# A change to a kernel

A Trainium2 kernel in Tile. Each change is traced through the code before it is run; then its result is given, and at the end why.

## The inputs

The reference program's inputs, by name, type and shape:

~~~text
x: float32 [1, 4096, 512]
ctx_1024: float32 [1, 3202, 512]
g_xattn: float32 [1]
g_ffn: float32 [1]
L0_xattn_w_sim: float32 [1536]
L0_xattn_b_sim: float32 [1]
L0_xattn_W_qv: float32 [2048, 512]
L0_xattn_b_qv: float32 [512]
L0_ffn_w_router: float32 [512, 8]
L0_ffn_b_router: float32 [8]
L0_ffn_w1: float32 [8, 512, 2048]
L0_ffn_b1: float32 [8, 2048]
L0_ffn_w2: float32 [8, 2048, 512]
L0_ffn_b2: float32 [8, 512]
~~~

## The kernel

This version passes the check below. Parts that the changes do not touch are left out, as marked.

~~~python
from contextlib import ExitStack
import concourse.bass as bass
from concourse import mybir, bass_isa
from concourse.masks import make_identity, make_upper_triangular
F32 = mybir.dt.float32
I32 = mybir.dt.int32
AF = mybir.ActivationFunctionType
ALU = mybir.AluOpType
AX = mybir.AxisListType
PSUM = bass.MemoryType.PSUM
DRAM = bass.MemoryType.DRAM
P = 128
EPS = 1e-5
EXP_FLOOR = -87.33654
def gated_layer(ctx, tc, x, x_t, ctxt, ctxt_t, ctxt_c, ctxt_r, g_xattn, g_ffn, w_sim, w_sim_r, b_sim, W_qv, W_qv_t, b_qv, b_qv_c, w_router, b_router, w1, b1, w2, b2, out):
    nc = tc.nc
    N, D = x.shape
    L = ctxt.shape[0]
    E, _, FF = w1.shape
    NT = N // P
    DC = D // P
    NF = FF // P
    CAP = max(1, int(1.25 * N / E))
    NST = CAP // P
    TG = 4 * P
    BW = D // 2 + E // 2
    B1 = D // 2 + E
    NG = N // TG
    assert NT * P == N and DC * P == D and NF * P == FF and NST * P == CAP and D == TG and L % 2 == 0 and NG * TG == N
    const = ctx.enter_context(tc.tile_pool(name="const", bufs=1))
    dram = ctx.enter_context(tc.tile_pool(name="dram", bufs=1, space=DRAM))
    ident = const.tile([P, P], F32, name="ident")
    make_identity(nc, ident)
    upper = const.tile([P, P], F32, name="upper")
    make_upper_triangular(nc, upper, val=1.0, diag=False)
    ones = const.tile([P, P], F32, name="ones")
    nc.vector.memset(ones, 1.0)
    neghalf = const.tile([P, 1], F32, name="neghalf")
    nc.gpsimd.memset(neghalf, -0.5)
    ws = const.tile([P, 3 * DC], F32, name="ws")
    nc.scalar.dma_start(ws, w_sim)
    NR = L % P
    wv = const.tile([P, 1 + NR, D], F32, name="wv")
    bsim = const.tile([P, 1], F32, name="bsim")
    nc.scalar.dma_start(bsim, b_sim.partition_broadcast(P))
    gx = const.tile([P, 1], F32, name="gx")
    nc.scalar.dma_start(gx, g_xattn.partition_broadcast(P))
    gf = const.tile([P, 1], F32, name="gf")
    nc.scalar.dma_start(gf, g_ffn.partition_broadcast(P))
    bqv = const.tile([P, D], F32, name="bqv")
# ... lines 51 to 53 left out
    qT_d = [dram.tile([P, DC, TG], F32, name=f"qT_d{g}", tag=f"qT_d{g}") for g in range(NG)]
    r_d = [dram.tile([P, 2, BW], F32, name=f"r_d{t}", tag=f"r_d{t}") for t in range(NT)]
    R = D + 4
    buf_d = dram.tile([E * CAP, R], F32, name="buf_d", tag="buf_d")
    hz = const.tile([P, NG, DC + 1], F32, name="hz")
    lmax = const.tile([P, NG], F32, name="lmax")
    hc = const.tile([P, DC], F32, name="hc")
    wrc = const.tile([P, DC, E], F32, name="wrc")
    nc.scalar.dma_start(wrc, w_router.rearrange("(c p) e -> p c e", p=P))
    we = const.tile([P, 4, DC, E], F32, name="we")
    sd = const.tile([P, NT], F32, name="sd")
    scales, normed = [], []
    def layernorm(sm, dst, src, t):
        st = sm.tile([P, 6], F32, name=f"st{t}", tag="st")
        with tc.issue_after(normed[-2]) if len(normed) > 1 else ExitStack():
            nc.vector.bn_stats(st, src)
        mv = sm.tile([P, 2], F32, name=f"mv{t}", tag="mv")
        nc.vector.bn_aggr(mv, st)
        rstd = sm.tile([P, 1], F32, name=f"rstd{t}", tag="rstd")
        ve = sm.tile([P, 1], F32, name=f"ve{t}", tag="ve")
# ... lines 74 to 80 left out
    def transposed(pool, src, name):
        ps = pool.tile([P, DC, P], F32, name=name, tag="tr")
        for c in range(DC):
            nc.tensor.transpose(ps[:, c, :], src[:, c * P : (c + 1) * P], ident)
        return ps
    NJ = L // (2 * P)
    LH = NJ * P
    LC = 2 * LH
    JH = NJ // 2
    PAIRS = [[j, j + 1] for j in range(0, NJ, 2)]
    assert NJ % 4 == 0 and LC + P + NR == L and 0 < NR <= 2
    with ExitStack() as s1:
        ee = s1.enter_context(tc.tile_pool(name="ee", bufs=1))
        kv = s1.enter_context(tc.tile_pool(name="kv", bufs=1))
        st = s1.enter_context(tc.tile_pool(name="st", bufs=5))
        sb = s1.enter_context(tc.tile_pool(name="sb1", bufs=1))
        sm = s1.enter_context(tc.tile_pool(name="sm1", bufs=2))
        ps_m = s1.enter_context(tc.tile_pool(name="ps_m1", bufs=6, space=PSUM))
        ps_tr = s1.enter_context(tc.tile_pool(name="ps_tr", bufs=2, space=PSUM))
        tt, ts, stt = nc.vector.tensor_tensor, nc.vector.tensor_scalar, nc.vector.scalar_tensor_tensor
        kt_d = [dram.tile([P, 7, 2, P], F32, name=f"kt_d{j}", tag=f"kt_d{j}") for j in range(NJ)]
        kc_d = dram.tile([P, 4, 2, P], F32, name="kc_d", tag="kc_d")
        KSLOT = {"1": 0, "2": 1, "7": 2, "4": 3, "5": 4, "6": 5, "3": 6}
        vs_d = [dram.tile([P, 4, JH, 256], F32, name=f"vs_d{i}", tag=f"vs_d{i}") for i in range(2)]
        vd_d = dram.tile([P, 256], F32, name="vd_d", tag="vd_d")
        wt_d = dram.tile([P, 8, DC, BW], F32, name="wt_d", tag="wt_d")
        bcol = kv.tile([P, DC], F32, name="bcol")
        nc.scalar.dma_start(bcol, b_qv_c)
        be = kv.tile([P, E], F32, name="be")
        E_t = []
        T_t = []
        def bank(name):
            return ps_m.tile([P, 2, 256], F32, name=name, tag="m")
        def diag_rows(dst, name, col):
            dg = sb.tile([P, 4, P], F32, name=f"dg{name}", tag="dg")
            tt(dg, ident.unsqueeze(1).to_broadcast([P, 4, P]), col.unsqueeze(2).to_broadcast([P, 4, P]), ALU.mult)
            return nc.tensor.matmul(dst, ones, dg.rearrange("p a b -> p (a b)"), start=True, stop=True)
        sw = kv.tile([P, 1 + NR], F32, name="sw")
        kr = kv.tile([P, NR], F32, name="kr")
        cr = kv.tile([P, DC, NR], F32, name="cr")
        nc.scalar.dma_start(cr, ctxt_r)
        live = {}
        queue = []
        mr_d = [dram.tile([2, 4, P], F32, name=f"mr_d{g}", tag=f"mr_d{g}") for g in range(NG)]
        eb_d = [dram.tile([1 + NR, 4, P], F32, name=f"eb_d{g}", tag=f"eb_d{g}") for g in range(NG)]
        def row_of(d):
            return d.flatten().partition_broadcast(P)
        def times_rows(q, dst, name):
            for k in range(1 + NR):
                junk = sb.tile([P, 4, P], F32, name=f"jq{name}_{k}", tag="dg").rearrange("p a b -> p (a b)")
                stt(junk, q, 1.0, wv[:, k, :], ALU.mult, ALU.mult, accum_out=dst[:, k : k + 1])
        def right_sums(g, qT, Qp):
            B11, B12, B21, B22 = (Qp[:, r : r + 2, c : c + 256] for r in (0, 2) for c in (0, 256))
            T1, T2, T4 = (sb.tile([P, 2, 256], F32, name=f"q{k}_{g}", tag=f"qt{k}") for k in (1, 2, 4))
            tt(T1, B12, B11, ALU.subtract)
            t2 = tt(T2, B22, T1, ALU.subtract)
            tt(B12, B22, B12, ALU.subtract)
            tt(T4, B21, T2, ALU.subtract)
            live[g] = {"qT": qT, "t2": t2, "B": {"1": B11, "6": T2, "7": B12, "5": T1, "2": B21, "4": T4, "3": B22}}
        def stage_a_first():
            qT = sb.tile([P, DC, TG], F32, name="qT0", tag="qT", bufs=2)
            Qp = sb.tile([P, DC, TG], F32, name="Qp0", tag="Qp")
            qs = []
            for t in range(4):
                q = sb.tile([P, D], F32, name=f"q{t}", tag="q" if t < 3 else "mb", bufs=3 if t < 3 else 1)
# ... lines 146 to 171 left out
        def left_rows(g, xw):
            tt(xw[:, :, 1:], xw[:, :, 1:], kr.unsqueeze(1).to_broadcast([P, 4, NR]), ALU.add)
            mr_ = sm.tile([P, 4], F32, name=f"mx{g}", tag="mxr")
            nc.vector.tensor_reduce(mr_, xw[:, :, 1:], AX.X, ALU.max)
            left[g] = xw, mr_
        def stage_a_rest(qs):
            w23 = sb.tile([P, 2, D], F32, name="w23", tag="vs", bufs=2)
            with tc.issue_after(queue[-1].ins):
                nc.sync.dma_start(w23.rearrange("p k d -> p (k d)"), w_sim_r[D:].partition_broadcast(P))
            for r in range(NR):
                junk = sb.tile([P, 4, P], F32, name=f"jk{r}", tag="dg").rearrange("p a b -> p (a b)")
# ... lines 183 to 185 left out
            xw = sm.tile([P, 4, 1 + NR], F32, name="xw0", tag="xw")
# ... lines 187 to 190 left out
            ps = ps_tr.tile([P, DC, P], F32, name="wrps", tag="tr")[:, 0, :E]
# ... lines 192 to 196 left out
            dg = sb.tile([P, 4, P], F32, name="dgb", tag="dg")
            for c in range(DC):
                ts(dg[:, c, :], ones, bcol[:, c : c + 1], None, ALU.mult)
            ps = ps_tr.tile([P, DC, P], F32, name="beps", tag="tr")[:, 0, :E]
# ... lines 201 to 203 left out
        def router_weights():
            parts = [[], [], [], []]
            a = sb.tile([P, DC, TG], F32, name="wq1", tag="hqT")
            parts[1].append((a, 0, D))
            a = sb.tile([P, 4, 2, BW], F32, name="wq2", tag="xr").rearrange("p a b c -> p (a b c)")[:, : DC * D]
            parts[2].append((a.rearrange("p (c f) -> p c f", c=DC), 0, D))
            for i, k in enumerate((2, 4)):
                parts[0].append((sb.tile([P, DC, 256], F32, name=f"wq0_{i}", tag=f"hs{k}"), i * 256, 256))
            for c in range(DC):
                t2 = ee.tile([P, 2, 256], F32, name=f"wq3_{c}", tag=f"T2{c}").rearrange("p a b -> p (a b)")
# ... lines 214 to 218 left out
            def products(ps, ks):
                for k in ks:
                    for a, f0, n in parts[k]:
                        for f in range(n // P):
                            for d in range(DC):
                                yield nc.tensor.matmul(
                                    ps[:, k, (f0 // P) + f, :], a[:, d, f * P : (f + 1) * P], wrc[:, d, :],
                                    start=k == ks[0] and f0 == 0 and f == 0 and d == 0, stop=d == DC - 1,
                                    skip_group_check=True,
                                )
            return products
        def behind(mm, products, n):
            for _ in range(n):
                with tc.issue_after(mm.ins):
                    mm = next(products, mm)
            return mm
        def stage_n(g):
            mv = sm.tile([P, 4, 2], F32, name=f"mv4_{g}", tag="mv4")
            xw = sm.tile([P, 4, 1 + NR], F32, name=f"xw{g}", tag="xw")
            mr = sm.tile([P, 2, 4], F32, name=f"mr{g}", tag="mr")
            mrb = sb.tile([P, 2, TG], F32, name=f"mrb{g}", tag="vc" if g > 1 else "hs1", bufs=2 if g > 1 else 1)
            for i in range(4):
                t = 4 * g + i
                q = sb.tile([P, D], F32, name=f"q{t}", tag="q", bufs=3)
                with tc.issue_after(queue[-1].ins):
                    nc.sync.dma_start(q, x[t * P : (t + 1) * P, :])
                st_ = sm.tile([P, 6], F32, name=f"st{t}", tag="st")
                nc.vector.bn_stats(st_, q)
                nc.vector.bn_aggr(mv[:, i, :], st_)
                times_rows(q, xw[:, i, :], t)
            ve = sm.tile([P, 4], F32, name=f"ve4_{g}", tag="ve4")
            nc.gpsimd.tensor_scalar(ve, mv[:, :, 1], EPS, None, ALU.add)
            nc.gpsimd.tensor_tensor(mr[:, 1, :], ve, neghalf.to_broadcast([P, 4]), ALU.pow)
            nc.gpsimd.tensor_copy(mr[:, 0, :], mv[:, :, 0])
            nc.gpsimd.dma_start(mr_d[g].rearrange("k i p -> p k i"), mr)
            nc.gpsimd.dma_start(mrb, row_of(mr_d[g]))
            nc.gpsimd.tensor_tensor(sd[:, 4 * g : 4 * g + 4], ve, mr[:, 1, :], ALU.mult)
            return mrb, mr, xw
        def stage_w(g, mr, xw):
            shape = [P, 4, 1 + NR]
            ms = sm.tile(shape, F32, name=f"ms{g}", tag="ms")
            tt(ms, mr[:, 0, :].unsqueeze(2).to_broadcast(shape), sw.unsqueeze(1).to_broadcast(shape), ALU.mult)
            tt(xw, xw, ms, ALU.subtract)
            tt(xw, xw, mr[:, 1, :].unsqueeze(2).to_broadcast(shape), ALU.mult)
            left_rows(g, xw)
        def load_queries(g):
            qT = sb.tile([P, DC, TG], F32, name=f"qT{g}", tag="qT", bufs=2)
            with tc.issue_after(queue[-1].ins):
                nc.sync.dma_start(qT, x_t[:, :, g * TG : (g + 1) * TG])
            return qT
        def stage_a(g, qT, mrb, last, exp):
            with tc.issue_after(last.ins):
                tt(qT, qT, mrb[:, 0, :].unsqueeze(1).to_broadcast([P, DC, TG]), ALU.subtract)
            tt(qT, qT, mrb[:, 1, :].unsqueeze(1).to_broadcast([P, DC, TG]), ALU.mult)
            Qp = sb.tile([P, DC, TG], F32, name=f"Qp{g}", tag="Qp")
            with tc.issue_after(exp.ins):
                for c in range(DC):
                    nc.scalar.activation(
                        Qp[:, c, :], qT[:, c, :], AF.Identity,
                        scale=ws[:, 2 * DC + c : 2 * DC + c + 1], bias=ws[:, DC + c : DC + c + 1],
                    )
                nc.scalar.dma_start(qT_d[g], qT)
            right_sums(g, qT, Qp)
        def build(j):
            kt = st.tile([P, 7, 2, P], F32, name=f"ktb{j}", tag="st")
            queue.append(nc.sync.dma_start(kt[:, 0:4].rearrange("p a b w -> p (a b) w"), ctxt_t[:, j, :, :]))
            A11, A12, A21, A22, S1, S2, S4 = (kt[:, k, :, :] for k in range(7))
            with tc.issue_after(live["norm"].ins if j < 2 else live[0]["t2"].ins):
                tt(S1, A21, A22, ALU.add)
                tt(S2, S1, A11, ALU.subtract)
            with tc.issue_after(live[0]["t2"].ins):
                tt(S4, A12, S2, ALU.subtract)
                tt(A21, A11, A21, ALU.subtract)
            return kt
        def build_rest():
            kc = st.tile([P, 4, 2, P], F32, name="kcb", tag="st")
            queue.append(nc.sync.dma_start(kc[:, 0:2].rearrange("p a b w -> p (a b) w"), ctxt_c))
            tt(kc[:, 2], kc[:, 0], kc[:, 1], ALU.add)
            nc.scalar.mul(kc[:, 3], kc[:, 0], -1.0)
            return kc
        def rows_of_pair(j):
            vc = st.tile([P, 2, D], F32, name=f"vc{j}", tag="st")
            with tc.issue_after(queue[-1].ins):
                if j < NJ:
                    rows = ctxt[:LC, :].rearrange("(h j p) d -> p h j d", h=2, p=P)[:, :, j, :]
                    queue.append(nc.sync.dma_start(vc, rows))
                else:
                    queue.append(nc.sync.dma_start(vc[:, 0, :], ctxt[LC : LC + P, :]))
            return vc
        def left_sums(name, vc, dst):
            vs = sb.tile([P, 4, 256], F32, name=f"vs{name}", tag="vs", bufs=2)
            A11, A21, A12, A22 = (vc[:, h, c : c + 256] for h in range(2) for c in (0, 256))
            tt(vs[:, 0, :], A21, A22, ALU.add)
            tt(vs[:, 1, :], vs[:, 0, :], A11, ALU.subtract)
            tt(vs[:, 2, :], A11, A21, ALU.subtract)
            total = tt(vs[:, 3, :], A12, vs[:, 1, :], ALU.subtract)
            nc.gpsimd.dma_start(dst, vs)
            return total
        def build_values(j, vc):
            return left_sums(f"v{j}", vc, vs_d[j // JH][:, :, j % JH, :])
        def build_rest_values(vc):
            vd = sb.tile([P, 256], F32, name="vd", tag="vs", bufs=2)
            tt(vd, vc[:, :256], vc[:, 256:], ALU.subtract)
            nc.gpsimd.dma_start(vd_d, vd)
        def build_weights(c):
            vc = sb.tile([P, 2, 2, BW], F32, name=f"wc{c}", tag="vc", bufs=2)
            for h in range(2):
                with tc.issue_after(queue[-1].ins):
                    nc.sync.dma_start(
                        vc[:, h, :, :256],
                        W_qv[(h + 1) * D + c * P : (h + 1) * D + (c + 1) * P, :].rearrange("p (j d) -> p j d", j=2),
                    )
            nc.vector.tensor_copy(vc[:, :, :, 256:], we[:, 1:3, c, :].rearrange("p h (j e) -> p h j e", j=2))
            nc.gpsimd.dma_start(wt_d[:, 0:4, c, :], vc.rearrange("p h j d -> p (h j) d"))
            B11, B12, B21, B22 = (vc[:, h, j, :] for h in range(2) for j in range(2))
            wt = sb.tile([P, 4, BW], F32, name=f"wt{c}", tag="vs", bufs=2)
            tt(wt[:, 0, :], B12, B11, ALU.subtract)
            tt(wt[:, 1, :], B22, wt[:, 0, :], ALU.subtract)
            tt(wt[:, 2, :], B22, B12, ALU.subtract)
            tt(wt[:, 3, :], B21, wt[:, 1, :], ALU.subtract)
            nc.gpsimd.dma_start(wt_d[:, 4:, c, :], wt)
        def load_keys(g, j):
            kt = st.tile([P, 7, 2, P], F32, name=f"kt{g}_{j}", tag="st")
            queue.append(nc.sync.dma_start(kt, kt_d[j]))
            return kt
        def load_rest(g):
            kc = st.tile([P, 4, 2, P], F32, name=f"kc{g}", tag="st")
            queue.append(nc.sync.dma_start(kc, kc_d))
            return kc
        def load_values(g, p, i, rest):
            vt = st.tile([P, JH + 1, 256], F32, name=f"vt{g}_{p}_{i}".replace(", ", "_"), tag="st")
# ... lines 350 to 360 left out
        def rest_of(c):
            return ctxt[LC : LC + P, c : c + 256]
        def chain(name, prod, done):
            def tmp(k):
                return sb.tile([P, 2, 256], F32, name=f"{k}{name}", tag=k)
# ... lines 366 to 388 left out
        def stage_s(g):
            B = live[g]["B"]
            M = sb.tile([P, 2, 2, 256], F32, name=f"M{g}", tag="M")
# ... lines 392 to 396 left out
            for jj, js in enumerate(PAIRS):
# ... lines 398 to 405 left out
                e = ee.tile([P, 2, 2, 2, 256], F32, name=f"E{g}_{jj}", tag=f"E{jj}")
                E_t.append(e)
                def prod(ps, p, start, stop):
                    for jl, j in enumerate(js):
                        for k in range(2):
                            nc.tensor.matmul(
                                ps[:, jl, :], kts[j][:, KSLOT[p], k, :], B[p][:, k, :],
                                start=start and jl == 0 and k == 0, stop=stop and k == 1, skip_group_check=True,
                            )
                e_add = chain(f"s{g}_{jj}", prod, lambda i, j: e[:, j, i, :, :])
                if g == 0:
                    for j in js:
                        nc.scalar.dma_start(kt_d[j], kts[j])
                if g == 0 and jj == 2:
                    with tc.issue_after(e_add.ins):
                        stage_a_rest(first_qs)
                if g == 0 and jj == 3:
                    live[g]["we"] = router_weights()
                if g == 1:
                    with tc.issue_after(e_add.ins):
                        if live["then"]:
                            live["then"].pop(0)()
                        if 0 < jj <= DC:
                            build_weights(jj - 1)
                if jj == 4 and 0 < g < NG - 1:
                    ahead[g + 1] = stage_n(g + 1)
                if jj == 0:
                    tt(M, e[:, :, 0], e[:, :, 1], ALU.max)
                else:
# ... lines 435 to 437 left out
            for i, terms in enumerate((((0, "1"), (1, "2")), ((2, "3"), (3, "7")))):
                for a, p in terms:
                    for k in range(2):
                        mm = nc.tensor.matmul(
                            ps[:, i, :], kc[:, a, k, :], B[p][:, k, :],
                            start=i == 0 and a == 0 and k == 0, stop=a % 2 == 1 and k == 1, skip_group_check=True,
# ... lines 444 to 446 left out
            ec = ee.tile([P, 2, 256], F32, name=f"Ec{g}", tag="Ec")
# ... lines 448 to 450 left out
            tt(M[:, :, 0, :], M[:, :, 0, :], ec, ALU.max)
            beside = iter(())
            if g == 0:
                pw = bank("we").rearrange("p a b -> p (a b)")[:, : 4 * DC * E]
                pw = pw.rearrange("p (k c e) -> p k c e", k=4, c=DC)
                beside = live[g]["we"](pw, [1, 2, 0, 3])
                live[g]["pw"] = pw
            mm = behind(mm, beside, 12)
            ps = ps_tr.tile([P, 4, P], F32, name=f"mps{g}", tag="tr")
            for i in range(4):
                with tc.issue_after(mm.ins):
                    mm = nc.tensor.transpose(ps[:, i, :], M[:, i // 2, 0, (i % 2) * P : (i % 2 + 1) * P], ident)
            mm = behind(mm, beside, 12)
            mt = sm.tile([P, 4], F32, name=f"mt{g}", tag="mt")
            nc.vector.tensor_reduce(mt, ps, AX.X, ALU.max)
            tt(mt, mt, left[g][1], ALU.max)
            ps = ps_tr.tile([P, 4, P], F32, name=f"mbps{g}", tag="tr").rearrange("p a b -> p (a b)")
            with tc.issue_after(mm.ins):
                mm = diag_rows(ps, f"m{g}", mt)
            live[g]["beside"], live[g]["mm"] = beside, behind(mm, beside, 24)
            m = sm.tile([P, 4], F32, name=f"m{g}", tag="mm")
            xw = left.pop(g)[0]
            live[g]["xw"] = xw
            stt(m, xw[:, :, 0], bsim, mt, ALU.add, ALU.add)
            tt(xw[:, :, 1:], xw[:, :, 1:], mt.unsqueeze(2).to_broadcast([P, 4, NR]), ALU.subtract)
            m1 = sm.tile([P, 1], F32, name=f"m1{g}", tag="m1")
            nc.vector.tensor_reduce(m1, m, AX.X, ALU.max)
            nc.gpsimd.partition_all_reduce(lmax[:, g : g + 1], m1, P, bass_isa.ReduceOp.max)
            nl = sm.tile([P, 1], F32, name=f"nl{g}", tag="nl")
            nc.gpsimd.tensor_scalar(nl, lmax[:, g : g + 1], -1.0, None, ALU.mult)
            live[g]["m"], live[g]["nl"] = m, nl
            mb = sb.tile([P, 2, 256], F32, name=f"mb{g}", tag="mb")
            nc.scalar.copy(mb.rearrange("p a b -> p (a b)"), ps)
            live[g]["mt"], live[g]["mb"] = mt, mb
        def stage_e(g, first):
# ... lines 486 to 490 left out
            def powers(e, m):
                live[g]["last"] = tt(e, e, m, ALU.subtract)
                live[g]["exp"] = nc.scalar.activation(e, e, AF.Exp)
                done.append(live[g]["exp"])
                if len(done) == 5:
                    with tc.issue_after(done[-1].ins):
                        pooled(g)
            def sums(lr, jj, SM):
                if jj:
                    tt(SM, E_t[0][:, lr] if jj == 1 else SM, E_t[jj][:, lr], ALU.add)
            def close(lr, SM):
                tt(SM[:, 0], SM[:, 0], SM[:, 1], ALU.add)
                tt(mb[:, lr, :], SM[:, 0, 0, :], SM[:, 0, 1, :], ALU.add)
                tt(mb[:, lr, :], mb[:, lr, :], ec[:, lr, :], ALU.add)
# ... lines 505 to 509 left out
            for lr in range(2):
                SM = sb.tile([P, 2, 2, 256], F32, name=f"SM{g}_{lr}", tag="M")
                for jj in range(n_jj + 1):
# ... lines 513 to 519 left out
                    if jj:
                        sums(lr, jj - 1, SM)
                        if lr and not first:
                            if jj == 1:
                                continue
                            for k in ([0, 1] if jj == 2 else [jj - 1]):
                                e = E_t[k]
                                t2 = ee.tile([P, 2, 256], F32, name=f"T2{g}_{k}", tag=f"T2{k}")
# ... lines 528 to 531 left out
        def stage_v(g, early, between):
            E, T = list(E_t), list(T_t)
            hqT = sb.tile([P, DC, TG], F32, name=f"hqT{g}", tag="hqT")
# ... lines 535 to 537 left out
            def product(ps, what, right, start=True, stop=True, rest=None, right_c=None):
                for i in range(2):
                    vt = load_values(g, what, i, rest)
                    js = list(range(i * JH, (i + 1) * JH)) + ([NJ] if i and rest is not None else [])
                    for j in js:
                        for b in range(2):
                            nc.tensor.matmul(
                                ps[b], vt[:, j - i * JH, b * P : (b + 1) * P], right(j) if j < NJ else right_c,
                                start=start and j == 0 and b == 0, stop=stop and i == 1 and j == js[-1],
                                skip_group_check=True,
                            )
            if g == 0:
                beside, mm = v["beside"], v["mm"]
                ps = [bank(f"vv{b}") for b in range(DC)]
                for j in range(NJ + 1):
                    vc = rows_of_pair(j)
                    for h in range(2 if j < NJ else 1):
                        for b in range(DC):
                            with tc.issue_after(mm.ins):
                                mm = nc.tensor.matmul(
                                    ps[b], vc[:, h, b * P : (b + 1) * P], E[j // 2][:, :, h, j % 2, :] if j < NJ else ec,
                                    start=j == 0 and h == 0, stop=j == NJ, skip_group_check=True,
                                )
                            mm = behind(mm, beside, 1)
                    with tc.issue_after(v["last"].ins):
                        if j < NJ:
                            total = build_values(j, vc)
                        else:
                            build_rest_values(vc[:, 0, :])
                    if j == 2:
                        with tc.issue_after(v["last"].ins):
                            nc.vector.tensor_copy(we, v["pw"])
                    if j == 3:
                        with tc.issue_after(v["last"].ins):
                            ahead[1] = stage_n(1)
                    if j == 5:
                        early()
                    if j == 8:
                        v["sums"] = total
                assert next(beside, 0) == 0
# ... lines 578 to 580 left out
            else:
                def right(lr, h):
                    return lambda j: E[j // 2][:, lr, h, j % 2, :]
                def right_t(j):
                    return T[j // 2][:, j % 2, :]
                def one(name):
                    ps = bank(f"{name}v{g}")
                    return ps, [ps[:, b, :] for b in range(2)]
                def tmp(k):
                    return sb.tile([P, 2, 256], F32, name=f"{k}v{g}", tag=k)
                def out(i, j):
                    return hqT[:, 2 * i : 2 * i + 2, j * 256 : (j + 1) * 256]
# ... lines 593 to 623 left out
            def rest_rows():
                for c in (2, 3, 0, 1):
                    for r in range(NR):
                        stt(hqT[:, c, :], v["prb"][r], cr[:, c, r : r + 1], hqT[:, c, :], ALU.mult, ALU.add)
                mb = v["mb"]
                ps = ps_tr.tile([P, 4, P], F32, name=f"rsps{g}", tag="tr")
                for i in range(4):
                    nc.tensor.matmul(
                        ps[:, 0, i : i + 1], mb[:, i // 2, (i % 2) * P : (i % 2 + 1) * P], ones[:, 0:1], start=True, stop=True
                    )
                ri = sm.tile([P, 4], F32, name=f"ri{g}", tag="ri")
                tt(ri, ps[:, 0, :4], v["eb"][:, 1, :], ALU.add)
                for r in range(1, NR):
                    tt(ri, ri, v["eb"][:, 1 + r, :], ALU.add)
                nc.vector.reciprocal(ri, ri)
                ts(ri, ri, tgx, None, ALU.mult)
                v["ri"] = ri
                for c in range(DC):
                    tt(v["qT"][:, c, :], v["qT"][:, c, :], hqT[:, c, :], ALU.mult)
            def left_operand():
                A11, A21 = (hqT[:, :, c : c + 256] for c in (0, 256))
                A12, A22 = (v["qT"][:, :, c : c + 256] for c in (0, 256))
                S1, S2, S4 = (sb.tile([P, DC, 256], F32, name=f"hs{k}_{g}", tag=f"hs{k}") for k in (1, 2, 4))
                tt(S1, A21, A22, ALU.add)
                tt(S2, S1, A11, ALU.subtract)
                tt(S4, A12, S2, ALU.subtract)
                tt(A21, A11, A21, ALU.subtract)
                v["A"] = {"1": A11, "6": S2, "7": A21, "5": S1, "2": A12, "4": A22, "3": S4}
                xr = sb.tile([P, 4, 2, BW], F32, name=f"xr{g}", tag="xr")
                for i in range(4):
                    t = 4 * g + i
                    with tc.issue_after(queue[-1].ins):
                        nc.sync.dma_start(xr[:, i, :, :256], x[t * P : (t + 1) * P, :].rearrange("p (j d) -> p j d", j=2))
                    with tc.issue_after(v["last"].ins):
                        tt(xr[:, i, :, :256], xr[:, i, :, :256], bqv.rearrange("p (j d) -> p j d", j=2), ALU.add)
                with tc.issue_after(v["last"].ins):
                    nc.vector.tensor_copy(
                        xr[:, :, :, 256:],
                        be.rearrange("p (j e) -> p j e", j=2).unsqueeze(1).to_broadcast([P, 4, 2, BW - 256]),
                    )
                v["x"] = xr
# ... lines 665 to 667 left out
            else:
                live["then"] = [rest_rows, left_operand]
        def pooled(g):
            eb = sm.tile([P, 1 + NR, 4], F32, name=f"eb{g}", tag="eb")
            nc.scalar.activation(eb[:, 0, :], live[g]["m"], AF.Exp, bias=live[g]["nl"])
            nc.scalar.activation(eb[:, 1:, :], live[g]["xw"][:, :, 1:].rearrange("p i r -> p r i"), AF.Exp)
            nc.gpsimd.dma_start(eb_d[g].rearrange("r i p -> p (r i)"), eb.rearrange("p r i -> p (r i)"))
            ebb = sb.tile([P, TG], F32, name=f"ebb{g}", tag="ebb")
            nc.gpsimd.dma_start(ebb, row_of(eb_d[g][0]))
            if g == 0:
                prb = [
                    ee.tile([P, 2, 256], F32, name=f"prb{g}_{r}", tag=f"T2{4 + r}").rearrange("p a b -> p (a b)")
                    for r in range(NR)
                ]
                for r in range(NR):
                    nc.gpsimd.dma_start(prb[r], row_of(eb_d[g][1 + r]))
            else:
                prb = sb.tile([P, NR, TG], F32, name=f"prb{g}", tag="vs", bufs=2)
                nc.gpsimd.dma_start(prb.rearrange("p r t -> p (r t)"), row_of(eb_d[g][1:]))
                prb = [prb[:, r, :] for r in range(NR)]
            live[g]["prb"] = prb
            live[g]["ebb"], live[g]["eb"] = ebb, eb
        def stage_z(g):
            v = live[g]
            ebb = v["ebb"]
            with tc.issue_after(v["exp"].ins):
                nc.scalar.activation(ebb, ebb, AF.Copy, accum_out=hz[:, g, DC : DC + 1])
            for c in range(DC):
                junk = sb.tile([P, 4, P], F32, name=f"jz{g}_{c}", tag="dg").rearrange("p a b -> p (a b)")
                stt(junk, v["qT"][:, c, :], 1.0, ebb, ALU.mult, ALU.mult, accum_out=hz[:, g, c : c + 1])
        def stage_d(g):
            v = live.pop(g)
            A, xs, ri = v["A"], v["x"], v["ri"]
            slot = {"1": 0, "2": 2, "3": 3, "5": 4, "6": 5, "7": 6, "4": 7}
            def banks(name):
                return [bank(f"{name}d{g}_{m}").rearrange("p a b -> p (a b)")[:, :BW] for m in range(2)]
            def prod(ps, p, start=True, stop=True):
                wt = st.tile([P, DC, BW], F32, name=f"wp{g}_{p}", tag="st")
                nc.sync.dma_start(wt, wt_d[:, slot[p], :, :])
                for m in range(2):
                    for k in range(DC):
                        nc.tensor.matmul(
                            ps[m], A[p][:, k, m * P : (m + 1) * P], wt[:, k, :],
                            start=start and k == 0, stop=stop and k == DC - 1, skip_group_check=True,
                        )
            def tmp(k):
                return sb.tile([P, 2, BW], F32, name=f"{k}d{g}", tag=k)
            def out(c, i, j):
                for m in range(2):
                    r = xs[:, 2 * i + m, j, :]
                    stt(r, c[m], ri[:, 2 * i + m : 2 * i + m + 1], r, ALU.mult, ALU.add)
            def total(dst, ps, u):
                for m in range(2):
                    tt(dst[:, m, :], ps[m], u[:, m, :], ALU.add)
                return dst
            def out_sum(ps, u, i, j):
                c = total(tmp("p1"), ps, u)
                out([c[:, m, :] for m in range(2)], i, j)
# ... lines 726 to 748 left out
        RH = R // 2
        zero = kv.tile([P, RH + 2], F32, name="zero")
# ... lines 751 to 761 left out
            def early():
                if g + 1 < NG:
                    live["qT"] = load_queries(g + 1)
            def between():
                if g + 1 < NG:
                    with tc.issue_after(live[g]["last"].ins):
                        stage_w(g + 1, *ahead[g + 1][1:])
                    stage_a(g + 1, live.pop("qT"), ahead[g + 1][0], live[g].get("sums", live[g]["last"]), live[g]["exp"])
                with tc.issue_after(live[g]["last"].ins):
                    stage_z(g)
                if g:
                    for _ in range(-(-E * NST // (NG - 1))):
                        if blocks:
                            i = blocks.pop()
                            with tc.issue_after(queue[-1].ins):
                                for h in range(2):
                                    nc.sync.dma_start(
                                        buf_d[i * P : (i + 1) * P, h * RH : (h + 1) * RH], zero[:, 2 * h : 2 * h + RH]
                                    )
            stage_v(g, early, between)
        stage_d(NG - 1)
        gm = sm.tile([P, 1], F32, name="gm", tag="m1")
        nc.vector.tensor_reduce(gm, lmax, AX.X, ALU.max, negate=True)
        fac = sm.tile([P, NG], F32, name="fac", tag="fac", bufs=1)
# ... lines 786 to 788 left out
        hsum = sm.tile([P, DC + 1], F32, name="hsum", tag="hsum", bufs=1)
        nc.vector.tensor_reduce(hsum, hs.rearrange("p t k -> p k t"), AX.X, ALU.add)
        zi = sm.tile([P, 1], F32, name="zi", tag="zi", bufs=1)
        nc.vector.reciprocal(zi, hsum[:, DC : DC + 1])
        ts(hc, hsum[:, :DC], zi, None, ALU.mult)
    wpool = ctx.enter_context(tc.tile_pool(name="wpool", bufs=1, side="right", reuse_waits="tile"))
    weights = {}
    FH = FF // 2
    KH = FH // P
    KQ = KH // 2
    def load_half(e, h):
        w1_t = wpool.tile([P, DC, FH], F32, name=f"w1_{e}_{h}", tag="w1", bufs=2)
        nc.sync.dma_start(w1_t, w1[e, :, h * FH : (h + 1) * FH].rearrange("(c p) f -> p c f", p=P))
        w2_t = wpool.tile([P, KH, D], F32, name=f"w2_{e}_{h}", tag="w2", bufs=2)
        nc.sync.dma_start(w2_t, w2[e, h * FH : (h + 1) * FH, :].rearrange("(c p) d -> p c d", p=P))
        weights[e, h] = (w1_t, w2_t)
    G = 4
    with ExitStack() as s2:
        c2 = s2.enter_context(tc.tile_pool(name="c2", bufs=1, reuse_waits="tile"))
        sb = s2.enter_context(tc.tile_pool(name="sb2", bufs=3, reuse_waits="tile"))
        sm = s2.enter_context(tc.tile_pool(name="sm2", bufs=4, reuse_waits="tile"))
        ps_mm = s2.enter_context(tc.tile_pool(name="ps_mm", bufs=3, space=PSUM, reuse_waits="tile"))
        ps_po = s2.enter_context(tc.tile_pool(name="ps_po", bufs=1, space=PSUM, reuse_waits="tile"))
        W1 = c2.tile([P, DC, 2, B1], F32, name="W1")
        W4 = c2.tile([P, DC, D], F32, name="W4")
# ... lines 814 to 827 left out
        br = c2.tile([P, E], F32, name="br")
        nc.sync.dma_start(br, b_router.partition_broadcast(P))
        rev_i = c2.tile([P, E], I32, name="rev_i")
        nc.gpsimd.iota(rev_i, pattern=[[-1, E]], base=E, channel_multiplier=0)
        rev = c2.tile([P, E], F32, name="rev")
        nc.vector.tensor_copy(rev, rev_i)
        past_i = c2.tile([P, 1], I32, name="past_i")
        nc.gpsimd.iota(past_i, pattern=[[0, 1]], base=2 * E * CAP, channel_multiplier=1)
        past = c2.tile([P, 1], F32, name="past")
        nc.vector.tensor_copy(past, past_i)
        tok_i = c2.tile([P, NT], I32, name="tok_i")
        nc.gpsimd.iota(tok_i, pattern=[[P, NT]], base=0, channel_multiplier=1)
        tok = c2.tile([P, NT], F32, name="tok")
        nc.vector.tensor_copy(tok, tok_i)
        first_i = c2.tile([P, E], I32, name="first_i")
        nc.gpsimd.iota(first_i, pattern=[[NST, E]], base=0, channel_multiplier=0)
        scatters = []
        STEPS = [list(range(t, t + G)) for t in range(0, NT - 2 * G, G)]
        STEPS += [list(range(t, t + G // 2)) for t in range(NT - 2 * G, NT, G // 2)]
        qTs = {}
        tt, ts, red = nc.vector.tensor_tensor, nc.vector.tensor_scalar, nc.vector.tensor_reduce
# ... lines 849 to 851 left out
        def small(name, shape, dt=F32):
            return sm.tile(shape, dt, name=name, tag=name.rstrip("0123456789"), bufs=3)
        def begin(g):
            s = Step()
            s.g, s.tiles, s.n = g, STEPS[g], len(STEPS[g])
            s.sum, s.ssd, s.lg = small(f"sum{g}", [P, s.n]), small(f"ssd{g}", [P, s.n]), small(f"lg{g}", [P, s.n, E])
            s.x1 = []
            s.base = small(f"base{g}", [P, s.n, E])
            return s
        def tile_mm(s, i):
            t = s.tiles[i]
            g, q = divmod(t, 4)
            if g not in qTs:
                qTs[g] = sb.tile([P, DC, TG], F32, name=f"q2T{g}", tag="q2T")
# ... lines 866 to 869 left out
            r = sb.tile([P, 2, BW], F32, name=f"r2_{t}", tag="r2", bufs=6)
            nc.sync.dma_start(r, r_d[t])
            ps = ps_mm.tile([P, 2, 512], F32, name=f"x1p{t}", tag="mm")
# ... lines 873 to 877 left out
            x1 = sb.tile([P, D], F32, name=f"x1_{t}", tag="x1", bufs=G + 2)
# ... lines 879 to 882 left out
            junk = sb.tile([P, D], F32, name=f"jx{t}", tag="jx", bufs=2)
# ... lines 884 to 896 left out
        def scale(s):
            g, n = s.g, s.n
            s.rstd = small(f"rstd{g}", [P, n])
            nc.gpsimd.tensor_scalar(s.rstd, s.ssd, float(D) ** -3, EPS, ALU.mult, ALU.add)
            return nc.gpsimd.tensor_tensor(s.rstd, s.rstd, neghalf.to_broadcast([P, n]), ALU.pow)
        def choose(s):
            g, n = s.g, s.n
            def T(name, shape):
                return small(f"{name}{g}", shape)
            def wide(a):
                return a.unsqueeze(2).to_broadcast([P, n, E])
# ... lines 908 to 912 left out
            s.xn = sb.tile([P, n, R], F32, name=f"xn{g}", tag="xn", bufs=5)
# ... lines 914 to 953 left out
        def place(s):
            g, n = s.g, s.n
            def T(name, shape, dt=F32):
                return small(f"{name}{g}", shape, dt)
            ps = ps_po.tile([P, G, E], F32, name=f"pos{g}", tag="pos")[:, :n, :]
# ... lines 959 to 998 left out
        def send(n):
            for _ in range(min(n, len(routed))):
                dispatch(*routed.pop(0))
        def place_prev():
            if prev is not None:
                place(prev)
                routed.extend((prev, i) for i in range(prev.n))
# ... lines 1006 to 1027 left out
    with ExitStack() as s3:
        sb = s3.enter_context(tc.tile_pool(name="sb3", bufs=2, reuse_waits="tile"))
        cb = s3.enter_context(tc.tile_pool(name="cb3", bufs=1, reuse_waits="tile"))
        ps_m = s3.enter_context(tc.tile_pool(name="ps_m", bufs=6, space=PSUM, reuse_waits="tile"))
        ps_tr = s3.enter_context(tc.tile_pool(name="ps_tr3", bufs=2, space=PSUM, reuse_waits="tile"))
        b1_t = cb.tile([P, E * NF], F32, name="b1_t", tag="b1")
        nc.sync.dma_start(b1_t, b1)
        HC = CAP // 2
        MH = 2 * P
        DH = D // 2
        tt = nc.vector.tensor_tensor
        sno_i = cb.tile([P, E * NST], I32, name="sno_i", tag="sno_i")
        nc.gpsimd.iota(sno_i, pattern=[[P, E * NST]], base=0, channel_multiplier=1)
        sno = cb.tile([P, E * NST], F32, name="sno", tag="sno")
        nc.vector.tensor_copy(sno, sno_i)
        accs = []
        for i in range(NST):
            a = cb.tile([P, D], F32, name=f"acc{i}", tag=f"acc{i}")
            nc.gpsimd.memset(a, 0.0)
            accs.append(a)
        def bank(name):
            return ps_m.tile([P, 512], F32, name=name, tag="m")
        def left_sums(S1, S2, S4, A11, A12, A21, A22):
            tt(S1, A21, A22, ALU.add)
            tt(S2, S1, A11, ALU.subtract)
            tt(S4, A12, S2, ALU.subtract)
            return tt(A21, A11, A21, ALU.subtract)
        def seven(tag, n, A11, A12, A22, S1, S2, S3, S4, B11, B21, B22, T1, T2, T3, T4, done):
            def prod(ps, A, B, start=True, stop=True):
                for i, (a, b) in enumerate(zip(A, B)):
                    nc.tensor.matmul(
                        ps, a, b, start=start and i == 0, stop=stop and i == len(A) - 1, skip_group_check=True
                    )
            pa = bank(f"pa{tag}")[:, :n]
            prod(pa, A11, B11, stop=False)
            p1 = sb.tile([P, HC], F32, name=f"p1{tag}", tag="p1")[:, :n]
# ... lines 1064 to 1066 left out
            u2 = sb.tile([P, HC], F32, name=f"u2{tag}", tag="u2")[:, :n]
# ... lines 1068 to 1070 left out
            u3 = sb.tile([P, HC], F32, name=f"u3{tag}", tag="u3")[:, :n]
# ... lines 1072 to 1083 left out
        def expert_in(e, after=None):
            xT = cb.tile([P, DC, CAP], F32, name=f"bT{e}", tag="bT")
            cf = sb.tile([P, NST], F32, name=f"cf{e}", tag="cf", bufs=E)
            ti = sb.tile([P, NST], I32, name=f"ti{e}", tag="ti", bufs=E)
            for s in range(NST):
                xb = sb.tile([P, R], F32, name=f"xb{e}_{s}", tag="xb", bufs=NST)
                ld = nc.sync.dma_start(xb, buf_d[e * CAP + s * P : e * CAP + (s + 1) * P, :])
                row_loads.append(ld.ins)
                if e == 0:
                    for i in scatters:
                        tc.add_manual_dep(
# ... lines 1095 to 1100 left out
                dc = sb.tile([P, 1], F32, name=f"dc{e}_{s}", tag="dc")
# ... lines 1102 to 1108 left out
            T1, T2, T4 = (cb.tile([P, 2, HC], F32, name=f"x{k}_{e}", tag=f"x{k}") for k in (1, 2, 4))
# ... lines 1110 to 1114 left out
        def rows_of(ti, s):
            return bass.IndirectOffsetOnAxis(ap=ti[:, s : s + 1], axis=0)
        def w1_sums(e, h):
            W = weights[e, h][0]
            A11, A12, A21, A22 = (W[:, c : c + 2, f * P * KQ : (f + 1) * P * KQ] for f in (0, 1) for c in (0, 2))
            S1, S2, S4 = (cb.tile([P, 2, P * KQ], F32, name=f"w1s{k}_{e}_{h}", tag=f"w1s{k}") for k in (1, 2, 4))
            last_sum[0] = left_sums(S1, S2, S4, A11, A12, A21, A22)
            return A11, A12, A22, S1, S2, A21, S4
        def w2_sums(e, h):
            W = weights[e, h][1]
            B11, B12, B21, B22 = (W[:, k : k + KQ, d : d + DH] for k in (0, KQ) for d in (0, DH))
            T1, T2, T3, T4 = (cb.tile([P, KQ, DH], F32, name=f"w2t{k}_{e}_{h}", tag=f"w2t{k}") for k in (1, 2, 3, 4))
            tt(T1, B12, B11, ALU.subtract)
            tt(T2, B22, T1, ALU.subtract)
            tt(T3, B22, B12, ALU.subtract)
            tt(T4, B21, T2, ALU.subtract)
            return tuple([b[:, k, :] for k in range(KQ)] for b in (B11, B21, B22, T1, T2, T3, T4))
# ... lines 1132 to 1137 left out
        for e in range(E):
            b2_t = sb.tile([P, D], F32, name=f"b2_{e}", tag="b2")
            nc.sync.dma_start(b2_t, b2[e].partition_broadcast(P))
            xs, cf, ti = nxt
            for s in range(NST):
# ... lines 1143 to 1146 left out
                for i in stored:
                    tc.add_manual_dep(
# ... lines 1149 to 1152 left out
            outs = [cb.tile([P, D], F32, name=f"o{e}_{s}", tag=f"o{s}") for s in range(NST)]
            for h in range(2):
                W2 = weights.pop((e, h))[1] if (e, h) != (0, 0) else weights[0, 0][1]
                weights[e, h] = (None, W2)
                hT = cb.tile([P, KH, CAP], F32, name=f"h{e}_{h}", tag="h")
                hS = [cb.tile([P, KQ, MH], F32, name=f"hs{k}_{e}_{h}", tag=f"hs{k}") for k in (1, 2, 4)]
                for f in range(KQ):
# ... lines 1160 to 1162 left out
                    def hidden(block, ps, u):
                        if block == "22":
                            tt(hi[:, HC:], ps, u, ALU.add)
                        elif block == "11":
                            nc.scalar.activation(lo[:, :HC], ps, AF.Gelu, bias=b_lo)
                        elif block == "21":
                            tt(hi[:, :HC], ps, u, ALU.add)
                            nc.scalar.activation(hi, hi, AF.Gelu, bias=b_hi)
                        else:
                            tt(lo[:, HC:], ps, u, ALU.add)
                            nc.scalar.activation(lo[:, HC:], lo[:, HC:], AF.Gelu, bias=b_lo)
                    A = [[a[:, k, f * P : (f + 1) * P] for k in range(2)] for a in w1s]
# ... lines 1175 to 1188 left out
                if ahead + 1 < 2 * E:
                    load_half(*divmod(ahead + 1, 2))
                def keep(dst, ps, u):
                    if h == 0 and u is None:
                        nc.scalar.copy(dst, ps)
                    elif h == 0:
                        tt(dst, ps, u, ALU.add)
                    else:
                        if u is not None:
                            tt(dst, dst, u, ALU.add)
                        tt(dst, ps, dst, ALU.add)
# ... lines 1200 to 1203 left out
                for m in range(2):
# ... lines 1205 to 1207 left out
                    A = [
# ... lines 1209 to 1213 left out
                    def result(block, ps, u):
                        i, j = int(block[0]) - 1, int(block[1]) - 1
                        keep(outs[2 * i + m][:, j * DH : (j + 1) * DH], ps, u)
# ... lines 1217 to 1229 left out
_PRE = ("L0_xattn_", "L0_ffn_")
def kernel(**inputs):
# ... lines 1232 to 1276 left out
    for name, v in arrays.items():
        feeds[f"in_{name}"] = np.ascontiguousarray(v)
        aps[name] = nc.dram_tensor(f"in_{name}", v.shape, mybir.dt.from_np(v.dtype), kind="ExternalInput").ap()
    aps["out"] = nc.dram_tensor("out", shape[1:], F32, kind="ExternalOutput").ap()
# ... lines 1281 to 1285 left out
~~~

## The check

Each version is built for the chip and then run in the instruction-level simulator with its race detector on. The run must end, and the outputs must be finite and agree with the reference within bounds. A version can fail by a data race, a semaphore race, a deadlock, NaN or inf, wrong values, a read of memory that it has not written, or a refusal by the build. The simulator fills memory that was never written with NaN and refuses most reads of bytes that still belong to an earlier tile. Tile gives a tile its slot at its first write; tiles of one tag take their slots in the order in which the code first writes them, while other ready work may be reordered; a deadlock over slots is found when the kernel is built. The race detector takes semaphore waits and drains, with what follows from them, as order. Queue order serves between TensorE's matmuls and transposes, except in the row-tile case below; on another engine it does not order a compute instruction's write after an earlier compute instruction's read, whatever the distance. It also counts as data races, when nothing orders them, two engines on one PSUM bank and 32-partition quadrant, reads included; two matmuls from different row tiles of one tiling mode into one bank and quadrant; and two Pool instructions in which different Q7 cores both read or both write the same 16 partitions, the cores being counted from each operand's start partition. A wait on an engine's compute instruction covers its earlier compute instructions. Most reads of SBUF or PSUM bytes last written under another tensor's name are refused, padding included.

## Change 1, to the kernel above

~~~diff
--- before.py
+++ after.py
@@ -277,7 +277,7 @@
                         Qp[:, c, :], qT[:, c, :], AF.Identity,
                         scale=ws[:, 2 * DC + c : 2 * DC + c + 1], bias=ws[:, DC + c : DC + c + 1],
                     )
-                nc.scalar.dma_start(qT_d[g], qT)
+                live["sent"] = nc.scalar.dma_start(qT_d[g], qT)
             right_sums(g, qT, Qp)
         def build(j):
             kt = st.tile([P, 7, 2, P], F32, name=f"ktb{j}", tag="st")
@@ -312,14 +312,14 @@
             tt(vs[:, 1, :], vs[:, 0, :], A11, ALU.subtract)
             tt(vs[:, 2, :], A11, A21, ALU.subtract)
             total = tt(vs[:, 3, :], A12, vs[:, 1, :], ALU.subtract)
-            nc.gpsimd.dma_start(dst, vs)
+            nc.scalar.dma_start(dst, vs)
             return total
         def build_values(j, vc):
             return left_sums(f"v{j}", vc, vs_d[j // JH][:, :, j % JH, :])
         def build_rest_values(vc):
             vd = sb.tile([P, 256], F32, name="vd", tag="vs", bufs=2)
             tt(vd, vc[:, :256], vc[:, 256:], ALU.subtract)
-            nc.gpsimd.dma_start(vd_d, vd)
+            nc.scalar.dma_start(vd_d, vd)
         def build_weights(c):
             vc = sb.tile([P, 2, 2, BW], F32, name=f"wc{c}", tag="vc", bufs=2)
             for h in range(2):
@@ -425,8 +425,8 @@
                     with tc.issue_after(e_add.ins):
                         if live["then"]:
                             live["then"].pop(0)()
-                        if 0 < jj <= DC:
-                            build_weights(jj - 1)
+                        if 0 < jj <= DC - 2:
+                            build_weights(jj + 1)
                 if jj == 4 and 0 < g < NG - 1:
                     ahead[g + 1] = stage_n(g + 1)
                 if jj == 0:
@@ -455,19 +455,19 @@
                 pw = pw.rearrange("p (k c e) -> p k c e", k=4, c=DC)
                 beside = live[g]["we"](pw, [1, 2, 0, 3])
                 live[g]["pw"] = pw
-            mm = behind(mm, beside, 12)
+            mm = behind(mm, beside, 6)
             ps = ps_tr.tile([P, 4, P], F32, name=f"mps{g}", tag="tr")
             for i in range(4):
                 with tc.issue_after(mm.ins):
                     mm = nc.tensor.transpose(ps[:, i, :], M[:, i // 2, 0, (i % 2) * P : (i % 2 + 1) * P], ident)
-            mm = behind(mm, beside, 12)
+            mm = behind(mm, beside, 7)
             mt = sm.tile([P, 4], F32, name=f"mt{g}", tag="mt")
             nc.vector.tensor_reduce(mt, ps, AX.X, ALU.max)
             tt(mt, mt, left[g][1], ALU.max)
             ps = ps_tr.tile([P, 4, P], F32, name=f"mbps{g}", tag="tr").rearrange("p a b -> p (a b)")
             with tc.issue_after(mm.ins):
                 mm = diag_rows(ps, f"m{g}", mt)
-            live[g]["beside"], live[g]["mm"] = beside, behind(mm, beside, 24)
+            live[g]["beside"], live[g]["mm"] = beside, behind(mm, beside, 8)
             m = sm.tile([P, 4], F32, name=f"m{g}", tag="mm")
             xw = left.pop(g)[0]
             live[g]["xw"] = xw
@@ -546,6 +546,20 @@
                                 start=start and j == 0 and b == 0, stop=stop and i == 1 and j == js[-1],
                                 skip_group_check=True,
                             )
+            def rows_and_bias():
+                xr = sb.tile([P, 4, 2, BW], F32, name=f"xr{g}", tag="xr")
+                for i in range(4):
+                    t = 4 * g + i
+                    with tc.issue_after(queue[-1].ins):
+                        nc.sync.dma_start(xr[:, i, :, :256], x[t * P : (t + 1) * P, :].rearrange("p (j d) -> p j d", j=2))
+                    with tc.issue_after(v["last"].ins):
+                        tt(xr[:, i, :, :256], xr[:, i, :, :256], bqv.rearrange("p (j d) -> p j d", j=2), ALU.add)
+                with tc.issue_after(v["last"].ins):
+                    nc.vector.tensor_copy(
+                        xr[:, :, :, 256:],
+                        be.rearrange("p (j e) -> p j e", j=2).unsqueeze(1).to_broadcast([P, 4, 2, BW - 256]),
+                    )
+                v["x"] = xr
             if g == 0:
                 beside, mm = v["beside"], v["mm"]
                 ps = [bank(f"vv{b}") for b in range(DC)]
@@ -564,7 +578,8 @@
                             total = build_values(j, vc)
                         else:
                             build_rest_values(vc[:, 0, :])
-                    if j == 2:
+                    if j == 5:
+                        assert next(beside, 0) == 0
                         with tc.issue_after(v["last"].ins):
                             nc.vector.tensor_copy(we, v["pw"])
                     if j == 3:
@@ -572,9 +587,13 @@
                             ahead[1] = stage_n(1)
                     if j == 5:
                         early()
+                    if j == 6:
+                        rows_and_bias()
+                    if j in (7, 9):
+                        with tc.issue_after(v["last"].ins):
+                            build_weights((j - 7) // 2)
                     if j == 8:
                         v["sums"] = total
-                assert next(beside, 0) == 0
                 for b in range(DC):
                     nc.scalar.copy(hqT[:, b, :], ps[b].rearrange("p a b -> p (a b)"))
                 between()
@@ -649,22 +668,10 @@
                 tt(S4, A12, S2, ALU.subtract)
                 tt(A21, A11, A21, ALU.subtract)
                 v["A"] = {"1": A11, "6": S2, "7": A21, "5": S1, "2": A12, "4": A22, "3": S4}
-                xr = sb.tile([P, 4, 2, BW], F32, name=f"xr{g}", tag="xr")
-                for i in range(4):
-                    t = 4 * g + i
-                    with tc.issue_after(queue[-1].ins):
-                        nc.sync.dma_start(xr[:, i, :, :256], x[t * P : (t + 1) * P, :].rearrange("p (j d) -> p j d", j=2))
-                    with tc.issue_after(v["last"].ins):
-                        tt(xr[:, i, :, :256], xr[:, i, :, :256], bqv.rearrange("p (j d) -> p j d", j=2), ALU.add)
-                with tc.issue_after(v["last"].ins):
-                    nc.vector.tensor_copy(
-                        xr[:, :, :, 256:],
-                        be.rearrange("p (j e) -> p j e", j=2).unsqueeze(1).to_broadcast([P, 4, 2, BW - 256]),
-                    )
-                v["x"] = xr
             if g:
                 rest_rows()
                 left_operand()
+                rows_and_bias()
             else:
                 live["then"] = [rest_rows, left_operand]
         def pooled(g):
@@ -690,7 +697,7 @@
         def stage_z(g):
             v = live[g]
             ebb = v["ebb"]
-            with tc.issue_after(v["exp"].ins):
+            with tc.issue_after(v["exp"].ins if g else live["sent"].ins):
                 nc.scalar.activation(ebb, ebb, AF.Copy, accum_out=hz[:, g, DC : DC + 1])
             for c in range(DC):
                 junk = sb.tile([P, 4, P], F32, name=f"jz{g}_{c}", tag="dg").rearrange("p a b -> p (a b)")
~~~

### Trace

1. The hunks in order.
 - `stage_a`: the scalar-queue DMA of `qT` to `qT_d[g]` is also stored as `live["sent"]`.
 - `left_sums` and `build_rest_values`: the stores of `vs` and `vd` (pool `sb`, tag `vs`, two slots) to `vs_d` and `vd_d` move from the Pool queue to the Activation queue.
 - `stage_s`, g == 1: `build_weights(jj - 1)` for jj 1 to 4 becomes `build_weights(jj + 1)` for jj 1 and 2 (tags `vc`, `vs`; DRAM `wt_d`).
 - `stage_s`: the counts given to `behind` go from 12, 12, 24 to 6, 7, 8 (PSUM bank `we`).
 - `stage_v`: a new function `rows_and_bias` (tag `xr`).
 - `stage_v`, g == 0: the copy into `we` moves from j == 2 to j == 5 behind an exhaustion assert; `rows_and_bias()` comes at j == 6; `build_weights` of 0 and 1 at j == 7 and 9; the final assert goes.
 - `left_operand` loses its `xr` part; for g > 0 `rows_and_bias()` follows it.
 - `stage_z(0)`: the activation is placed after `live["sent"]` instead of `v["exp"]`.

2. `live["sent"]`: is it set before `stage_z(0)` reads it? `between()` runs `stage_a(g + 1, ...)` under `if g + 1 < NG`, then `stage_z(g)`. The kernel serves g == 1 throughout, with `ahead[1] = stage_n(1)` unconditional at g == 0, so NG is at least 2 and the key exists. The key is a string, beside integer group keys and others such as `"then"`. The DMA is issued from the Activation engine, and the constrained activation is on that engine, so the edge applies. For g > 0 the old `v["exp"]` stays.

3. Can that edge close a cycle? The DMA of `qT1` needs the two DVE operations on `qT1`, which follow `live[0]["sums"]` and need `mrb1`. `mrb1` comes from `stage_n(1)`. None of these reads `hz` or the in-place copy of `ebb`. `Qp1` takes the slot of `Qp0`, whose last readers are the matmuls of `stage_s(0)`. The `jz` tiles of tag `dg` are first written after, in code order. No path leads back from the DMA to `stage_z(0)`.

4. The moved stores: does the change of queue lose an order? `vs` is written by DVE and read by the DMA, and `vs_d` is read later by `load_values`. Tile tracks the tile accesses and makes the semaphores, whichever queue issues. The Trainium skill's DMA page ties casts and accumulation to the Pool path; these copies are F32 to F32 with no accumulation, so the Activation queue may issue them. The destination `vs_d[j // JH][:, :, j % JH, :]` is [128, 4, 256] with partitions in dim 0 and contiguous 1 KiB runs, about 4 write runs per partition, far from the 65,535 limit on that page. `vd_d` is [128, 256], also plain.

5. How many trips are there? `PAIRS` must reach jj == 4, since the old code built c = 3 at jj == 4, and `ahead[g + 1] = stage_n(g + 1)` sits there. Hence NJ >= 10, and with `NJ % 4 == 0`, NJ >= 12. So `for j in range(NJ + 1)` includes 5, 6, 7, 8 and 9, all below NJ. The `build_weights` calls are `(7 - 7) // 2 = 0` and `(9 - 7) // 2 = 1`; then jj = 1 gives 2 and jj = 2 gives 3, with `DC - 2 = 2` because D == TG == 512. All four c of `wt_d` are written, each once, before `stage_d(0)` can read `wt_d[:, slot[p], :, :]`. In the printed code `stage_d` reads `live.pop(g)`'s `A`, which `left_operand` sets at jj == 1, the earliest point for that. The calling line is left out; a call between jj == 1 and jj == 2 would also have found c = 1 to 3 missing in the passing order, so the new order is everywhere at least as early.

6. The assert at j == 5: are the router products spent? `products` yields per k: k = 1 has n = 512, so 4 f times 4 d = 16. k = 2 likewise 16. k = 0 has two parts of 256, 2 x 2 x 4 = 16. The k = 3 parts are partly left out, but `pw` has DC blocks per k and D rows to contract, so a complete set is 16. The total is 64. `stage_s` takes 6 + 7 + 8 = 21. In `stage_v`, each j below NJ runs 2 h by 4 b with one `behind(..., 1)`: 8 each. After j = 5 that is 48, so 69 >= 64. The generator is exhausted, `next(beside, 0)` returns 0, and all products are traced before `tensor_copy(we, v["pw"])`. The last product falls in j = 5 (43 needed, 40 taken through j = 4). Had the copy stayed at j = 2, only 45 would have been traced; it did not.

7. Does the longer life of the `we` bank starve PSUM? Tag `m` has six slots. During the g == 0 loop `vv0` to `vv3` and `we` hold five, as they did before at j = 0 to 2. No printed line in the loop asks for another `m` tile: `stage_n`, `early`, `build_values`, `build_weights` and `rows_and_bias` use none. The copy is DVE on a bank whose TensorE writers precede it as tracked dependencies, and later matmuls go to the `vv` banks. Only the first product sets `start`; the later blocks overwrite on clear bits, and spreading the products more thinly changes nothing there, since the `vv` groups own other banks.

8. `we` readers: `build_weights(0)` at j == 7 copies `we[:, 1:3, 0, :]`. The sole printed writer is the copy at j == 5, earlier in code, so the read is a tracked read after write. The c = 2, 3 calls are later still.

9. Tag `xr` has one slot. Order of first writes: `wq2` in `router_weights`, then `xr0` at j == 6. The readers of `wq2` are the products of k = 2, the second sixteen, traced well before. Can the `xr0` load block the sync queue against them? Those matmuls need rows 0 to 5 at most, loaded before; the `xr` load is ordered after `queue[-1]`, the load of `vc6`. No wait returns to it. The `xr0` contents are columns 0 to 255 by DMA plus `bqv`, and 256 on from `be`; all of `BW` is written for both j. `be` belongs to `stage_a_rest` at jj == 2 of `stage_s(0)`; its writing line is left out, but that function comes earlier than j == 6. `v["last"]` is set by `stage_e(0)`, and the same loop already used it at j = 0. `xr0` stays until `stage_d(0)`, and `xr1` follows in `stage_v(1)` as before.

10. Tags `vc` and `vs`: could the two slots jam? The sequence of `vs` is `vs0` to `vs7`, `wt0`, `vs8`, `vs9`, `wt1`, `vs10` onward, `vd`. Each is released by its own store plus DVE reads. `wt0` needs the `wc0` loads (after the `vc7` load) and `we` (after the products of j = 5). The `vc7` load needs slot space in `st`, freed by the matmuls and sums of earlier rows. Nothing there needs `vs8`. `wc0` and `wc1` fill the two `vc` slots, `wc2` and `wc3` reuse them after their stores, and `mrb2` at jj == 4 comes after all four. `v["sums"]` at j == 8 is after `wt0`, and no step of `wt0` waits for `stage_a(1)`.

11. `left_operand` without `xr`: `v["x"]` for g == 0 is set at j == 6 and for g > 0 by the call after it, so `stage_d` finds it. The function closes over `g`, `v`, `queue`, `bqv` and `be`; `v` is in use at once in the g == 0 branch, so it is bound. No tag or size is new, so space does not grow.

12. Weighing: no fault was established. The riskiest new access is the early `xr0` write over `wq2`, closed by `assert next(beside, 0) == 0` at j == 5 ahead of `rows_and_bias()`. The residual risk lies in left-out lines of `router_weights` (the k = 3 count) and in slot scheduling. The forecast is a pass.

Verdict before the run: it passes the check (chance of passing: 86 in 100).

### Result

The version passed the check. It also gave the right result on a Trainium2 chip.

## Why change 1 passed

A near version read memory that it had not written, or went out of bounds:

~~~text
RuntimeError: Attempt to read data for psum tensor we_740 (id: 38) accessed memory that's potentially conflicting with
  - p6s0_5_686 (line 113, 
~~~

From that version to this one:

~~~diff
--- before.py
+++ after.py
@@ -278,5 +278,5 @@
                         scale=ws[:, 2 * DC + c : 2 * DC + c + 1], bias=ws[:, DC + c : DC + c + 1],
                     )
-                nc.scalar.dma_start(qT_d[g], qT)
+                live["sent"] = nc.scalar.dma_start(qT_d[g], qT)
             right_sums(g, qT, Qp)
         def build(j):
@@ -579,5 +579,6 @@
                         else:
                             build_rest_values(vc[:, 0, :])
-                    if j == 2:
+                    if j == 5:
+                        assert next(beside, 0) == 0
                         with tc.issue_after(v["last"].ins):
                             nc.vector.tensor_copy(we, v["pw"])
@@ -594,5 +595,4 @@
                     if j == 8:
                         v["sums"] = total
-                assert next(beside, 0) == 0
                 for b in range(DC):
                     nc.scalar.copy(hqT[:, b, :], ps[b].rearrange("p a b -> p (a b)"))
@@ -698,5 +698,5 @@
             v = live[g]
             ebb = v["ebb"]
-            with tc.issue_after(v["exp"].ins):
+            with tc.issue_after(v["exp"].ins if g else live["sent"].ins):
                 nc.scalar.activation(ebb, ebb, AF.Copy, accum_out=hz[:, g, DC : DC + 1])
             for c in range(DC):
~~~

The easiest place to break was the copy `nc.vector.tensor_copy(we, v["pw"])`. It reads the whole `pw` view, while its router products are now traced more thinly: 6 + 7 + 8 = 21 in `stage_s`, then `behind(mm, beside, 1)` eight times for each j. Tile orders the copy only behind products traced before it. With 64 products (the k = 3 part lines are left out; 16 follows from `pw`), 21 + 48 = 69 turns by the end of j == 5 exhaust the generator. `assert next(beside, 0) == 0` directly before the copy proves this at build time, whatever the count.

The near version has the same thin counts but copies at j == 2, when 21 + 24 = 45 products were traced. The remaining columns of the bank were unwritten under the `we` name and still carried the bytes of an earlier bank tile. The message names that pair: a read of `we_740` against `p6s0_5_686`. Its assert stood after the loop, where the generator had run dry anyway, so it caught nothing.

The starting kernel also copied at j == 2, protected by 12 + 12 + 24 + 24 = 72 turns. The rule, that most reads of bytes of an earlier tile are refused, comes from the check and the message; the counts come from the code.

The trace in hindsight. The forecast was right. Step 6 decided it: 21 turns before `stage_v`, 8 for each j, 69 by the end of j == 5 against 64, and 45 had the copy stayed at j == 2, which is the near version's fault. Step 6 rested on left-out lines for the k = 3 parts, and step 9 on the left-out writer of `be`; the passed assert and the pass settle the first, and the pass supports the second. Step 10's doubt about slots is settled for the build, since the kernel built. Step 12 named the `xr0` write as the riskiest access, closed by the same assert.

To carry over. When interleaved producer instructions are spread more thinly, recount how many are traced before the first read of their result, and see that an exhaustion assert stands directly before that read rather than after the loop.
